# A change to a kernel

A Trainium2 kernel in Tile for eight cores. Each change is traced through the code before it is run; then its result is given, and at the end why.

## The inputs

From the reference program:

~~~python
kernel_name = 'mk_seq_postln_d1_jaxref_r4_91a93c'
~~~

The reference program's inputs, by name, type and shape, before any split over the cores:

~~~text
L0_attn_x: bfloat16 [16, 512, 256]
L0_attn_Wq: bfloat16 [256, 256]
L0_attn_Wk: bfloat16 [256, 256]
L0_attn_Wv: bfloat16 [256, 256]
L0_attn_gq: bfloat16 [16]
L0_attn_gk: bfloat16 [16]
L0_attn_Wo: bfloat16 [256, 256]
L0_attn_bo: bfloat16 [256]
L0_attn_ln_w: bfloat16 [256]
L0_attn_ln_b: bfloat16 [256]
L0_ffn_ln_gamma: bfloat16 [256]
L0_ffn_ln_beta: bfloat16 [256]
L0_ffn_mu: bfloat16 [256, 16, 16]
L0_ffn_scale: bfloat16 [1]
L0_ffn_w1: bfloat16 [16, 256, 64]
L0_ffn_b1: bfloat16 [16, 64]
L0_ffn_w2: bfloat16 [16, 64, 256]
L0_ffn_b2: bfloat16 [16, 256]
~~~

## The kernel

This version passes the check below. Parts that the changes do not touch are left out, as marked.

~~~python
import contextlib
import numpy as np
import ml_dtypes
from concourse import mybir, bass
from concourse.libnrt import get_dma_mask_from_physical, PhysicalAddress, logical_to_physical_core_id
A = mybir.ActivationFunctionType
O = mybir.AluOpType
X = mybir.AxisListType.X
BF = mybir.dt.bfloat16
F32 = mybir.dt.float32
THRESH = 0.29514
SHARP = 15.0
EPS = 1e-5
# ... lines 14 to 36 left out
class Counted:
    def __init__(self, eng):
        self.eng, self.cols = eng, 0
    def matmul(self, out, lhsT, rhs, **kw):
        self.cols += int(np.prod(rhs.shape[1:]))
        return self.eng.matmul(out, lhsT=lhsT, rhs=rhs, **kw)
    def transpose(self, out, in_, ident):
        self.cols += 128
        return self.eng.transpose(out, in_, ident)
def kernel(tc, ins, outs):
    nc = tc.nc
    I = {k.replace("L0_", ""): v for k, v in ins.items()}
    out = outs[0]
    x = I["attn_x"]
    V, S, G = nc.vector, nc.scalar, nc.gpsimd
    T = Counted(nc.tensor)
    ET_ = mybir.EngineType
    with contextlib.ExitStack() as es:
# ... lines 55 to 61 stand in the diff
        turn = {k: 0 for k in banks}
        def psum(kind, shape, dt):
            t = banks[kind][turn[kind] % 2]
            turn[kind] += 1
            n = int(np.prod(shape[1:]))
            ap = t[:] if dt == F32 else t[:].bitcast(dt)
            ap = ap[0:shape[0], 0:n]
            if len(shape) == 3:
                ap = ap.rearrange("p (a b) -> p a b", a=shape[1])
            elif len(shape) == 4:
                ap = ap.rearrange("p (a b c) -> p a b c", a=shape[1], b=shape[2])
            return ap
        def misc(shape, dt=F32):
            return psum("mi", shape, dt)
        def avt(shape, dt=F32):
            return psum("av", shape, dt)
        def big(shape, dt=F32):
            return psum("sc", shape, dt)
# ... lines 80 to 82 left out
        xt = [cp.tile([128, 4, 256], BF, name=f"x{b}") for b in range(2)]
# ... lines 84 to 87 left out
        wqk = cp.tile([128, 2, 512], BF, name="wqk")
        wv = cp.tile([128, 2, 256], BF, name="wv")
        wo = cp.tile([128, 2, 256], BF, name="wo")
        cols = cp.tile([128, 4], BF, name="cols")
        g16 = cp.tile([16, 2], BF, name="g16")
        nc.sync.dma_start(out=xt[0][:, 0:2, :], in_=xr[0][:, 0:2, :])
        S.dma_start(out=ct[:], in_=ctab[:, :])
        nc.sync.dma_start(out=wqk[:, :, 0:256], in_=I["attn_Wq"].rearrange("(k p) n -> p k n", p=128))
        S.dma_start(out=wqk[:, :, 256:512], in_=I["attn_Wk"].rearrange("(k p) n -> p k n", p=128))
        S.preload_act_table_set("natural_log_exp_and_others")
        with nc.allow_non_contiguous_dma(reason="small columns"):
            G.dma_start(out=cols[:, 0:2], in_=I["attn_ln_w"].rearrange("(k p) -> p k", p=128))
            G.dma_start(out=cols[:, 2:4], in_=I["attn_ln_b"].rearrange("(k p) -> p k", p=128))
            G.dma_start(out=g16[:, 0:1], in_=I["attn_gq"].rearrange("(p o) -> p o", o=1))
            G.dma_start(out=g16[:, 1:2], in_=I["attn_gk"].rearrange("(p o) -> p o", o=1))
        nc.sync.dma_start(out=xt[0][:, 2:4, :], in_=xr[0][:, 2:4, :])
# ... lines 104 to 106 left out
        nc.sync.dma_start(out=xt[1][:], in_=xr[1])
        nc.sync.dma_start_transpose(out=xTt[1][:], in_=x[1])
        wor = I["attn_Wo"].rearrange("(g q c d) n -> c q d g n", g=2, q=2, c=4, d=16)
        for c in range(4):
            for q in range(2):
                nc.sync.dma_start(out=wo[32 * c + 16 * q:32 * c + 16 * q + 16], in_=wor[c, q])
        rows = cp.tile([128, 3, 256], BF, name="rows")
        for i, k in enumerate(("attn_bo", "ffn_ln_gamma", "ffn_ln_beta")):
            nc.sync.dma_start(out=rows[:, i, :], in_=I[k].rearrange("(o d) -> o d", o=1).to_broadcast([128, 256]))
# ... lines 116 to 133 left out
        ident = ct[:, 0:128]
# ... lines 135 to 138 left out
        V.memset(epst[:], EPS)
        ones = cp.tile([128, 128], BF, name="ones")
        V.memset(ones[:], 1.0)
        mk = cp.tile([128, 6], F32, name="mk")
        V.tensor_copy(mk[:], ct[:, 256:262])
        colf = cp.tile([128, 4], F32, name="colf")
        mhalf = cp.tile([128, 8], F32, name="mhalf")
        G.memset(mhalf[:], -0.5)
        onesf = cp.tile([128, 128], F32, name="onesf")
        G.memset(onesf[:], 1.0)
# ... lines 149 to 151 left out
        for b in range(2):
            vp = cp.tile([128, 4, 2, 256], BF, name=f"vpad{b}")
            G.memset(vp[:].bitcast(U32), 0)
            vpad.append(vp)
        for b in range(2):
            h_ = cp.tile([128, 8, 32], BF, name=f"hbd{b}")
            G.memset(h_[:].bitcast(U32), 0)
            hbd.append(h_)
# ... lines 160 to 162 left out
        xb = [cp.tile([128, 4, 256], F32, name=f"xb{b}") for b in range(2)]
# ... lines 164 to 167 left out
        for k in range(2):
            for g in range(2):
                G.tensor_copy(wvp[:, k, 128 * g:128 * g + 128].rearrange("p (c q d) -> p q c d", c=4, q=2),
# ... lines 171 to 173 left out
        def newton(dst, src, n, pool=False):
            y = dst
            t = wk.tile([128, n], F32, name=f"nt{n}")
            V.tensor_scalar(y.bitcast(I32), src.bitcast(I32), 1, None, O.arith_shift_right)
            V.tensor_scalar(y.bitcast(I32), y.bitcast(I32), -1, 0x5F3759DF, O.mult, O.add)
            for _ in range(3):
                if pool:
                    G.tensor_tensor(t[:], y, y, O.mult)
                    G.tensor_tensor(t[:], t[:], src, O.mult)
                    G.tensor_scalar(t[:], t[:], -0.5, 1.5, O.mult, O.add)
                    G.tensor_tensor(y, t[:], y, O.mult)
                else:
                    V.tensor_tensor(t[:], y, y, O.mult)
                    V.scalar_tensor_tensor(t[:], t[:], -0.5, src, O.mult, O.mult)
                    V.scalar_tensor_tensor(y, t[:], 1.5, y, O.add, O.mult)
        def h16(ap):
            return ap.rearrange("p (h d) -> p h d", d=16)
        def prologue0():
            stats = cp.tile([128, 4, 6], F32, name="stats0")
            mv = cp.tile([128, 4, 2], F32, name="mv0")
            lv = cp.tile([128, 4], F32, name="lv0")
            rs = cp.tile([128, 4], F32, name="rs0")
            xh = wk.tile([128, 4, 256], BF, name="xh0", tag="t_xh", bufs=1)
            xnT = wk.tile([128, 2, 512], BF, name="xnT0", tag="t_xnT", bufs=1)
            sq = wk.tile([128, 4, 512], F32, name="sq0", tag="t_sq", bufs=1)
            ss = cp.tile([128, 128], F32, name="ss0")
            rn = cp.tile([128, 128], F32, name="rn0")
            qkh = wk.tile([128, 4, 512], BF, name="qkh0", tag="t_qkh", bufs=1)
            pqs = []
            def lnorm(h):
                for c in (2 * h, 2 * h + 1):
                    V.bn_stats(stats[:, c, :], xt[0][:, c, :])
                    V.bn_aggr(mv[:, c, :], stats[:, c, :])
                s2 = slice(2 * h, 2 * h + 2)
                S.activation(lv[:, s2], mv[:, s2, 1], A.Ln, bias=epst[:])
                S.activation(rs[:, s2], lv[:, s2], A.Exp, scale=-0.5)
                if h == 0:
                    V.tensor_copy(colf[:], cols[:])
            def project(h):
                for c in (2 * h, 2 * h + 1):
                    V.tensor_scalar(xh[:, c, :], xt[0][:, c, :], mv[:, c, 0:1], rs[:, c:c + 1], O.subtract, O.mult)
                for k in range(2):
                    tn = misc([128, 256], BF)
                    for ci in range(2):
                        T.transpose(tn[:, ci * 128:(ci + 1) * 128], xh[:, 2 * h + ci, k * 128:(k + 1) * 128], ident)
                    dst = xnT[:, k, h * 256:(h + 1) * 256]
                    if k == 0:
                        V.tensor_scalar(dst, tn[:], colf[:, 0:1], colf[:, 2:3], O.mult, O.add)
                    else:
                        S.activation(dst, tn[:], A.Identity, scale=colf[:, 1:2], bias=colf[:, 3:4])
                for ci in range(2):
                    c = 2 * h + ci
                    pq = (avt if h == 0 else misc)([128, 512])
                    for k in range(2):
                        T.matmul(pq[:], lhsT=xnT[:, k, c * 128:(c + 1) * 128], rhs=wqk[:, k, :], start=k == 0, stop=k == 1)
                    S.activation(sq[:, c, :], pq[:], A.Square)
                    pqs.append(pq)
            def norm(h):
                for c in (2 * h, 2 * h + 1):
                    V.tensor_reduce(ss[:, c * 32:(c + 1) * 32], h16(sq[:, c, :]), X, O.add)
                sl = slice(64 * h, 64 * h + 64)
                V.tensor_scalar_max(ss[:, sl], ss[:, sl], 1e-24)
                if h == 0:
                    S.activation(rn[:, sl], ss[:, sl], A.Ln)
                    S.activation(rn[:, sl], rn[:, sl], A.Exp, scale=-0.5)
                    S.preload_act_table(A.Sigmoid)
                else:
                    newton(rn[:, sl], ss[:, sl], 64)
                for ci in range(2):
                    c = 2 * h + ci
# ... lines 244 to 273 stand in the diff
                gm = cp.tile([128, 2], F32, name=f"gm{p}")
                V.tensor_scalar(gm[:], gc[:], mk[:, p:p + 1], None, O.mult)
                V.tensor_scalar(gqm[p][:], cu[:, 640:768], gm[:, 0:1], None, O.mult)
                V.tensor_scalar(gkm[p][:], cu[:, 640:768].rearrange("p (h d) -> p h d", d=16)[:, :, 0], gm[:, 1:2], None, O.mult)
        def values(b):
            for c2 in range(2):
                pg = misc([128, 2, 2, 8])
                for c in range(2):
                    cc = c2 * 2 + c
# ... lines 283 to 295 stand in the diff
                    sg = gk[:].rearrange("p c (h q) -> p c h q", q=2)[:, :, :, q].unsqueeze(3).to_broadcast([128, 2, 8, 16])
                    V.tensor_tensor(dst, sv, sg, O.mult)
                yield
        def gates(b):
            for g in range(2):
                pg = misc([128, 512])
                for p in range(2):
# ... lines 303 to 310 stand in the diff
            mv = cp.tile([128, 4, 2], F32, name="mv1")
            ve = cp.tile([128, 4], F32, name="ve1")
            rs = cp.tile([128, 4], F32, name="rs1")
            xh = wk.tile([128, 4, 256], BF, name="xh1", tag="t_xh", bufs=1)
            xhT = cp.tile([128, 4, 2, 128], BF, name="xhT1")
            xnT = wk.tile([128, 2, 512], BF, name="xnT1", tag="t_xnT", bufs=1)
# ... lines 317 to 358 stand in the diff
            t0 = th * 256
            sc = big([128, 2, 2, 256])
            for par in range(2):
                for jj in range(2):
                    j = jp * 2 + jj
                    T.matmul(sc[:, jj, par, :], lhsT=kT[b][par][32 * j:32 * j + 32, g, s * 128:(s + 1) * 128],
                             rhs=qT[b][par][32 * j:32 * j + 32, g, t0:t0 + 256], start=True, stop=True, tile_position=(32 * j, 0))
            rt = wk.tile([128, 2, 2, 256], BF, name="rt", tag="rt", bufs=14)
            S.activation(rt[:], sc[:], A.Sigmoid, scale=SHARP)
            return rt
        def gather(b, th, g, s, jp, rt):
            key = (b, th, g)
            if key not in avs:
                avs[key] = [avt([128, 512]), 0]
            av, n = avs[key]
            av = av[:, 0:256]
            for jj in range(2):
                for par in range(2):
                    c = 2 * jj + par
                    T.matmul(av[32 * c:32 * c + 32, :], lhsT=vpad[b][:, s, jp, g * 128 + 32 * c:g * 128 + 32 * c + 32],
                             rhs=rt[:, jj, par, :], start=n == 0, stop=n == 7, tile_position=(0, 32 * c))
            avs[key][1] = n + 1
            if n == 7:
                if g == 0:
                    st[b][f"coll{th}"] = cp.tile([128, 2, 256], BF, name=f"coll{b}{th}")
                V.tensor_tensor(st[b][f"coll{th}"][:, g, :], av[:], gs[b][:, g, th * 256:th * 256 + 256], O.mult)
        def post(b, th, tail=False):
            d = st[b]
            if th == 0:
                d["x1"] = cp.tile([128, 4, 256], F32, name=f"x1{b}")
                d["xn"] = cp.tile([128, 4, 256], BF, name=f"xn{b}")
# ... lines 390 to 428 stand in the diff
            if not dma:
                tp = misc([128, 2, 256], BF)
                for k in range(2):
                    for cc in range(2):
                        T.transpose(tp[:, k, cc * 128:(cc + 1) * 128], xu[:, cc, k * 128:(k + 1) * 128], ident)
                V.tensor_copy(d["xuT"][:, :, th * 256:th * 256 + 256], tp[:])
            else:
                for cc in range(2):
                    c = th * 2 + cc
                    nc.sync.dma_start_transpose(out=d["xuT"][:, :, c * 128:(c + 1) * 128], in_=xu[:, cc, :])
        def prep_mu():
# ... lines 440 to 445 stand in the diff
                    T.matmul(pn[:, sh:sh + 1], lhsT=m2[:, k, sh * 128:(sh + 1) * 128], rhs=ones[:, 0:1], start=k == 0, stop=k == 1)
            nm = wk.tile([128, 2], F32, name="nm")
# ... lines 448 to 459 stand in the diff
            yield
        def logT(dst, b, sh, stop=True):
            for k in range(2):
                T.matmul(dst, lhsT=mus[:, k, sh * 128:(sh + 1) * 128], rhs=st[b]["xuT"][:, k, :], start=k == 0, stop=stop and k == 1)
        def ffn_a(b, tail=False):
            d = st[b]
            xuT = d["xuT"]
            nr = wk.tile([128, 4], F32, name="nr")
            d["dr"] = dr = wk.tile([128, 4, 128], BF, name="dr")
            d["ncx"] = ncx = wk.tile([128, 2], F32, name="ncx")
            if tail:
                d["LT"] = LT = big([128, 2, 512])
                for sh in range(2):
                    logT(LT[:, sh, :], b, sh)
                V.tensor_reduce(ncx[:], LT[:], X, O.max, negate=True)
            else:
                for sh in range(2):
                    LT = misc([128, 512])
                    logT(LT[:], b, sh)
                    V.tensor_reduce(ncx[:, sh:sh + 1], LT[:], X, O.max, negate=True)
                    yield
            for c2 in range(2):
                L = misc([128, 2, 256])
                for c in range(2):
                    for k in range(2):
                        T.matmul(L[:, c, :], lhsT=xuT[:, k, (c2 * 2 + c) * 128:(c2 * 2 + c + 1) * 128], rhs=mus[:, k, :], start=k == 0, stop=k == 1)
                V.tensor_reduce(nr[:, c2 * 2:c2 * 2 + 2], L[:], X, O.max, negate=True)
                for c in range(2):
                    V.tensor_scalar(dr[:, c2 * 2 + c, :], ident, nr[:, c2 * 2 + c:c2 * 2 + c + 1], None, O.mult)
                yield
        def exp_mm(b, tail=False):
            d = st[b]
            if tail:
                LT = [d["LT"][:, 0, :], d["LT"][:, 1, :]]
            else:
                LT = []
                for sh in range(2):
                    t = misc([128, 512])
                    logT(t[:], b, sh)
                    LT.append(t[:])
            L2 = big([128, 2, 512])
            for sh in range(2):
                logT(L2[:, sh, :], b, sh, stop=False)
                T.matmul(L2[:, sh, :], lhsT=ones[:], rhs=d["dr"][:].rearrange("p c n -> p (c n)"), start=False, stop=True)
            d["LTs"], d["L2"] = LT, L2
        def exps(b):
            d = st[b]
            LT, L2 = d["LTs"], d["L2"]
            d["ET"] = wk.tile([128, 2, 512], BF, name="ET", bufs=1)
            d["CT"] = wk.tile([128, 2, 512], BF, name="CT", bufs=1)
            d["den"] = wk.tile([128, 2], F32, name="den")
            S.preload_act_table(A.Exp)
            for sh in range(2):
                S.activation(d["ET"][:, sh, :], LT[sh], A.Exp, bias=d["ncx"][:, sh:sh + 1], accum_out=d["den"][:, sh:sh + 1])
            S.activation(d["CT"][:], L2[:], A.Exp)
            S.preload_act_table(A.Sigmoid)
        def ffn_b(b, tail=False):
            d = st[b]
            ET, CT, den, xn = d["ET"], d["CT"], d["den"], d["xn"]
            rd = wk.tile([128, 2], F32, name="rd")
            E = wk.tile([128, 2, 4, 128], BF, name="E", bufs=1)
            V.reciprocal(rd[:], den[:])
            for sh in range(2):
                V.tensor_scalar(ET[:, sh, :], ET[:, sh, :], rd[:, sh:sh + 1], None, O.mult)
                if tail:
                    te = misc([128, 4, 128], BF)
                    for c in range(4):
                        T.transpose(te[:, c, :], ET[:, sh, c * 128:(c + 1) * 128], ident)
                    if sh == 0:
                        V.tensor_copy(E[:, sh], te[:])
                    else:
                        S.copy(E[:, sh], te[:])
            if not tail:
                nc.sync.dma_start_transpose(out=E[:].rearrange("p a c t -> p (a c) t"), in_=ET[:].rearrange("p a n -> p (a n)"))
            yield
            sT = wk.tile([128, 2, 256], BF, name="sT")
            for k in range(2):
                pst = misc([128, 256])
                for c in range(4):
                    T.matmul(pst[:].rearrange("p (a s) -> p a s", a=2), lhsT=xn[:, c, k * 128:(k + 1) * 128], rhs=E[:, :, c, :], start=c == 0, stop=c == 3)
                if tail and k == 1:
                    S.copy(sT[:, k, :], pst[:])
                else:
                    V.tensor_copy(sT[:, k, :], pst[:])
            yield
            hp = misc([128, 8, 32])
            T.matmul(hp[:].rearrange("p a b -> p (a b)"), lhsT=b1[:], rhs=sel8, start=True, stop=False, skip_group_check=True)
            for q in range(8):
                for k in range(2):
                    T.matmul(hp[:, q, :], lhsT=w1[:, k, 2 * q:2 * q + 2, :].rearrange("p a b -> p (a b)"), rhs=sT[:, k, 32 * q:32 * q + 32], start=False, stop=k == 1, skip_group_check=True)
            d["hp"] = hp
            cs = misc([128, 4])
            for c in range(4):
                for sh in range(2):
                    T.matmul(cs[:, c:c + 1], lhsT=CT[:, sh, c * 128:(c + 1) * 128], rhs=ones[:, 0:1], start=sh == 0, stop=sh == 1)
            d["rc"] = wk.tile([128, 4], F32, name="rc")
            V.reciprocal(d["rc"][:], cs[:])
            yield
        def erf(b):
            d = st[b]
            d["er"] = wk.tile([128, 8, 32], F32, name="er")
            S.activation(d["er"][:], d["hp"][:], A.Erf, scale=float(1.0 / np.sqrt(2.0)))
        def ffn_c(b, tail=False):
            d = st[b]
            er, hp, CT, rc, x1 = d["er"], d["hp"], d["CT"], d["rc"], d["x1"]
# ... lines 565 to 570 stand in the diff
            for q in range(8):
                r = 32 * (q % 4)
                T.matmul(so[r:r + 32, q // 4, :], lhsT=hbd[b][:, q, :], rhs=w2[:, q, :], start=False, stop=True, skip_group_check=True, tile_position=(0, r))
            sos = wk.tile([128, 2, 256], BF, name="sos")
# ... lines 575 to 596 stand in the diff
                r = arm.logical % 8
                if r == 0:
                    if slot == 0:
                        cc_.wait_entry_barrier(synchronizes=[every[b][:]])
                    cc_.wait_inc(cc_.sems[slot], 80, acquire=[every[b][:, :, c0 * 256:c1 * 256]])
                    continue
                dst = PhysicalAddress.from_phys(logical_to_physical_core_id(arm.logical - r))
                m = get_dma_mask_from_physical(int(arm) % 128, dst.phys)
                cc_.remote_dma(every[b][:, r - 1, c0 * 256:c1 * 256], fin[:, c0:c1, :].rearrange("p c d -> p (c d)"),
                               remote_sem=cc_.sems[slot], pid=dst.pnc, routing_id=dst.rid, dma_engine_mask=m)
        def store(b, c0, c1):
            fin = st[b]["fin"]
            nc.sync.dma_start(out=out[b].rearrange("(c p) d -> p c d", p=128)[:, c0:c1, :], in_=fin[:, c0:c1, :])
            for r in range(1, 8):
                nc.sync.dma_start(out=out[2 * r + b].rearrange("(c p) d -> p c d", p=128)[:, c0:c1, :],
                                  in_=every[b][:, r - 1, c0 * 256:c1 * 256].rearrange("p (c d) -> p c d", d=256))
        def run(gen):
            for _ in gen:
                pass
        def nx(gen):
            next(gen, None)
# ... lines 618 to 625 stand in the diff
        project(0)
        project(1)
        order = []
        for b in range(2):
            order += [(b, 0, g, s, jp) for g in range(2) for s in range(2) for jp in range(2)]
            order += [(b, 0, g, s, jp) for g in range(2) for s in range(2, 4) for jp in range(2)]
            order += [(b, 1, g, s, jp) for g in range(2) for s in range(4) for jp in range(2)]
        rts, done = {}, [0]
        def sc_(i):
            if i < 64:
                rts[i] = scores(*order[i])
        def av_(hi):
# ... lines 638 to 728 stand in the diff
        run(fb[1])
        erf(1)
        run(fc[1])
        with tc.collective(replica_groups=[list(range(8))], shared_outs=[every[1][:]], sems=2, stream="late") as cc_:
            send(cc_, 1, 0, 0, 2)
            send(cc_, 1, 1, 2, 4)
        store(1, 0, 2)
        store(1, 2, 4)
~~~

## The check

Each version is built for the chip and then run in the instruction-level simulator with its race detector on. The run must end, and the outputs must be finite and agree with the reference within bounds. A version can fail by a data race, a semaphore race, a deadlock, NaN or inf, wrong values, a read of memory that it has not written, or a refusal by the build. The simulator fills memory that was never written with NaN and refuses most reads of bytes that still belong to an earlier tile. Tile gives a tile its slot at its first write; tiles of one tag take their slots in the order in which the code first writes them, while other ready work may be reordered; a deadlock over slots is found when the kernel is built. The race detector takes semaphore waits and drains, with what follows from them, as order. Queue order serves between TensorE's matmuls and transposes, except in the row-tile case below; on another engine it does not order a compute instruction's write after an earlier compute instruction's read, whatever the distance. It also counts as data races, when nothing orders them, two engines on one PSUM bank and 32-partition quadrant, reads included; two matmuls from different row tiles of one tiling mode into one bank and quadrant; and two Pool instructions in which different Q7 cores both read or both write the same 16 partitions, the cores being counted from each operand's start partition. A wait on an engine's compute instruction covers its earlier compute instructions. Most reads of SBUF or PSUM bytes last written under another tensor's name are refused, padding included.

## Change 1, to the kernel above

~~~diff
--- before.py
+++ after.py
@@ -55,7 +55,7 @@
         cp = es.enter_context(tc.tile_pool(name="const", bufs=1))
         wk = es.enter_context(tc.tile_pool(name="work", bufs=2))
         ps = es.enter_context(tc.tile_pool(name="psum", bufs=1, space=bass.MemoryType.PSUM))
-        es.enter_context(tc.manual_schedule(engines={ET_.Activation, ET_.PE}))
+        es.enter_context(tc.manual_schedule(engines={ET_.Activation, ET_.PE, ET_.DVE, ET_.Pool}))
         banks = {"sc": [ps.tile([128, 1024], F32, name=f"sc{i}") for i in range(2)],
                  "av": [ps.tile([128, 512], F32, name=f"av{i}") for i in range(2)],
                  "mi": [ps.tile([128, 512], F32, name=f"mi{i}") for i in range(2)]}
@@ -244,30 +244,31 @@
                     V.tensor_tensor(h16(qkh[:, c, :]), h16(pqs[2 * h + ci][:]),
                                     rn[:, c * 32:(c + 1) * 32].unsqueeze(2).to_broadcast([128, 32, 16]), O.mult)
             def back(h):
-                if h == 0:
-                    tq, tk = big([128, 2, 256], BF), big([128, 2, 256], BF)
-                else:
-                    tq, tk = avt([128, 2, 256], BF), avt([128, 2, 256], BF)
+                new = big if h == 0 else misc
+                tg = []
                 for g in range(2):
-                    for ci in range(2):
-                        T.transpose(tq[:, g, ci * 128:(ci + 1) * 128], qkh[:, 2 * h + ci, g * 128:(g + 1) * 128], ident)
-                    for ci in range(2):
-                        T.transpose(tk[:, g, ci * 128:(ci + 1) * 128], qkh[:, 2 * h + ci, 256 + g * 128:256 + (g + 1) * 128], ident)
+                    tq = new([128, 2, 256], BF)
+                    tg.append(tq)
+                    for w in range(2):
+                        for ci in range(2):
+                            T.transpose(tq[:, w, ci * 128:(ci + 1) * 128], qkh[:, 2 * h + ci, w * 256 + g * 128:w * 256 + (g + 1) * 128], ident)
                 yield
                 for g in range(2):
                     for p in range(2):
                         dk = kT[0][p][:, g, h * 256:(h + 1) * 256]
-                        V.tensor_scalar(dk, tk[:, g, :], mk[:, p:p + 1], mk[:, 4 + p:5 + p], O.mult, O.add)
+                        V.tensor_scalar(dk, tg[g][:, 1, :], mk[:, p:p + 1], mk[:, 4 + p:5 + p], O.mult, O.add)
                     for p in range(2):
                         dq = qT[0][p][:, g, h * 256:(h + 1) * 256]
-                        if h == 0:
-                            S.activation(dq, tq[:, g, :], A.Identity, scale=mk[:, p:p + 1], bias=mk[:, 2 + p:3 + p])
+                        if h == 0 and g == 0:
+                            S.activation(dq, tg[g][:, 0, :], A.Identity, scale=mk[:, p:p + 1], bias=mk[:, 2 + p:3 + p])
                         else:
-                            V.tensor_scalar(dq, tq[:, g, :], mk[:, p:p + 1], mk[:, 2 + p:3 + p], O.mult, O.add)
+                            V.tensor_scalar(dq, tg[g][:, 0, :], mk[:, p:p + 1], mk[:, 2 + p:3 + p], O.mult, O.add)
+                    yield
             return lnorm, project, norm, back
         def gate_consts():
-            pg = avt([128, 2])
+            pg = misc([128, 2])
             T.matmul(pg[:], lhsT=cu[0:16, 512:640], rhs=g16[:], start=True, stop=True)
+            yield
             gc = cp.tile([128, 2], F32, name="gc")
             V.tensor_copy(gc[:], pg[:])
             for p in range(2):
@@ -283,13 +284,13 @@
                     for g in range(2):
                         for p in range(2):
                             T.matmul(pg[:, c, g, :], lhsT=kT[b][p][:, g, cc * 128:(cc + 1) * 128], rhs=gkm[p][:], start=p == 0, stop=p == 1)
-                gk = wk.tile([128, 2, 16], F32, name="gk")
-                V.tensor_copy(gk[:], pg.rearrange("p c g h -> p c (g h)"))
                 pv = misc([128, 2, 256])
                 for c in range(2):
                     cc = c2 * 2 + c
                     for k in range(2):
                         T.matmul(pv[:, c, :], lhsT=xTt[b][:, k, cc * 128:(cc + 1) * 128], rhs=wvp[:, k, :], start=k == 0, stop=k == 1)
+                gk = wk.tile([128, 2, 16], F32, name="gk")
+                V.tensor_copy(gk[:], pg.rearrange("p c g h -> p c (g h)"))
                 for q in range(2):
                     dst = vpad[b][:, c2 * 2:c2 * 2 + 2, q, :].rearrange("p c (h q d) -> p c h q d", q=2, d=16)[:, :, :, q, :]
                     sv = pv.rearrange("p c (h q d) -> p c h q d", q=2, d=16)[:, :, :, q, :]
@@ -303,8 +304,10 @@
                     T.matmul(pg[:], lhsT=gqm[p][:], rhs=qT[b][p][:, g, :], start=p == 0, stop=p == 1)
                 V.tensor_copy(gs[b][:, g, :], pg[:])
                 yield
+        def resid(b):
             for c in range(4):
                 G.tensor_tensor(xb[b][:, c, :], xt[b][:, c, :], rows[:, 0, :], O.add)
+                yield
         def prologue1():
             b = 1
             stats = cp.tile([128, 4, 6], F32, name="stats1")
@@ -317,42 +320,61 @@
             for c in range(4):
                 V.bn_stats(stats[:, c, :], xt[b][:, c, :])
                 V.bn_aggr(mv[:, c, :], stats[:, c, :])
+                if c == 1:
+                    yield
             V.tensor_scalar(ve[:], mv[:, :, 1], EPS, None, O.add)
             G.tensor_tensor(rs[:], ve[:], mhalf[:, 0:4], O.pow)
             yield
             for c in range(4):
-                G.tensor_scalar(xh[:, c, :], xt[b][:, c, :], mv[:, c, 0:1], rs[:, c:c + 1], O.subtract, O.mult)
+                V.tensor_scalar(xh[:, c, :], xt[b][:, c, :], mv[:, c, 0:1], rs[:, c:c + 1], O.subtract, O.mult)
             nc.sync.dma_start_transpose(out=xhT[:].rearrange("p c k t -> p (c k) t"), in_=xh[:].rearrange("p c d -> p (c d)"))
             yield
             for k in range(2):
-                G.tensor_scalar(xnT[:, k, :].rearrange("p (c t) -> p c t", c=4), xhT[:, :, k, :], colf[:, k:k + 1], colf[:, 2 + k:3 + k], O.mult, O.add)
+                V.tensor_scalar(xnT[:, k, :].rearrange("p (c t) -> p c t", c=4), xhT[:, :, k, :], colf[:, k:k + 1], colf[:, 2 + k:3 + k], O.mult, O.add)
+            yield
             ss = cp.tile([128, 128], F32, name="ss1")
             rn = cp.tile([128, 128], F32, name="rn1")
             qr = wk.tile([128, 4, 512], F32, name="qr1", tag="t_sq", bufs=1)
             qkh = wk.tile([128, 4, 512], BF, name="qkh1", tag="t_qkh", bufs=1)
             qkT = cp.tile([128, 4, 4, 128], BF, name="qkT1")
-            for c in range(4):
-                pq = misc([128, 512])
-                for k in range(2):
-                    T.matmul(pq[:], lhsT=xnT[:, k, c * 128:(c + 1) * 128], rhs=wqk[:, k, :], start=k == 0, stop=k == 1)
-                V.tensor_copy(qr[:, c, :], pq[:])
-                sq = wk.tile([128, 512], BF, name="sq1")
-                G.tensor_tensor(sq[:], qr[:, c, :], qr[:, c, :], O.mult)
-                V.tensor_reduce(ss[:, c * 32:(c + 1) * 32], h16(sq[:]), X, O.add)
-                yield
-            for h in range(2):
+            sqs = {}
+            def red(c):
+                V.tensor_reduce(ss[:, c * 32:(c + 1) * 32], h16(sqs[c][:]), X, O.add)
+            def norm_h(h):
                 hs = slice(64 * h, 64 * h + 64)
                 V.tensor_scalar_max(ss[:, hs], ss[:, hs], 1e-24)
-                newton(rn[:, hs], ss[:, hs], 64, True)
+                newton(rn[:, hs], ss[:, hs], 64)
+            def mul_h(h):
                 for c in (2 * h, 2 * h + 1):
                     V.tensor_tensor(h16(qkh[:, c, :]), h16(qr[:, c, :]),
                                     rn[:, c * 32:(c + 1) * 32].unsqueeze(2).to_broadcast([128, 32, 16]), O.mult)
                 cs = slice(2 * h, 2 * h + 2)
                 nc.sync.dma_start_transpose(out=qkT[:, cs].rearrange("p c k t -> p (c k) t"), in_=qkh[:, cs, :].rearrange("p c d -> p (c d)"))
+            def split_h(h):
+                cs = slice(2 * h, 2 * h + 2)
                 for p in range(2):
                     for (dst, off, cc) in ((kT, 2, 4), (qT, 0, 2)):
-                        eng = G if p == 0 else V
-                        eng.tensor_scalar(dst[b][p][:, :, 256 * h:256 * h + 256].rearrange("p g (c t) -> p c g t", c=2), qkT[:, cs, off:off + 2, :], mk[:, p:p + 1], mk[:, cc + p:cc + p + 1], O.mult, O.add)
+                        V.tensor_scalar(dst[b][p][:, :, 256 * h:256 * h + 256].rearrange("p g (c t) -> p c g t", c=2), qkT[:, cs, off:off + 2, :], mk[:, p:p + 1], mk[:, cc + p:cc + p + 1], O.mult, O.add)
+            for c in range(4):
+                pq = misc([128, 512])
+                for k in range(2):
+                    T.matmul(pq[:], lhsT=xnT[:, k, c * 128:(c + 1) * 128], rhs=wqk[:, k, :], start=k == 0, stop=k == 1)
+                if c > 0:
+                    red(c - 1)
+                V.tensor_copy(qr[:, c, :], pq[:])
+                sqs[c] = wk.tile([128, 512], BF, name="sq1")
+                G.tensor_tensor(sqs[c][:], qr[:, c, :], qr[:, c, :], O.mult)
+                yield
+            red(3)
+            norm_h(0)
+            mul_h(0)
+            yield
+            norm_h(1)
+            mul_h(1)
+            yield
+            split_h(0)
+            yield
+            split_h(1)
             yield
         avs = {}
         def scores(b, th, g, s, jp):
@@ -390,39 +412,54 @@
                 d["xuT"] = cp.tile([128, 2, 512], BF, name=f"xuT{b}")
             coll = d[f"coll{th}"]
             xu = wk.tile([128, 2, 256], BF, name="xu")
+            py = misc([128, 2, 256])
+            for cc in range(2):
+                for g in range(2):
+                    T.matmul(py[:, cc, :], lhsT=coll[:, g, cc * 128:(cc + 1) * 128], rhs=wo[:, g, :], start=g == 0, stop=g == 1)
+            yield
+            z = wk.tile([128, 2, 256], F32, name="z")
+            stt = wk.tile([128, 2, 6], F32, name="stt")
+            mv = wk.tile([128, 2, 2], F32, name="mvz")
+            vv = wk.tile([128, 2, 2], F32, name="vv")
+            rr = wk.tile([128, 2, 2], F32, name="rr")
+            for cc in range(2):
+                V.tensor_tensor(z[:, cc, :], py[:, cc, :], xb[b][:, th * 2 + cc, :], O.add)
+                V.bn_stats(stt[:, cc, :], z[:, cc, :])
+                V.bn_aggr(mv[:, cc, :], stt[:, cc, :])
+            V.tensor_scalar(vv[:, :, 0], mv[:, :, 1], EPS, None, O.add)
+            V.tensor_scalar(vv[:, :, 1], mv[:, :, 1], 1.0 + EPS, EPS * EPS, O.mult, O.add)
+            G.tensor_tensor(rr[:], vv[:], mhalf[:, 0:4].rearrange("p (a b) -> p a b", a=2), O.pow)
+            yield
+            xg = wk.tile([128, 2, 256], F32, name="xg", bufs=1)
+            sq = wk.tile([128, 2], F32, name="sqs")
+            rn = wk.tile([128, 2], F32, name="rn2")
+            for cc in range(2):
+                V.scalar_tensor_tensor(xg[:, cc, :], z[:, cc, :], mv[:, cc, 0:1], rows[:, 1, :], O.subtract, O.mult)
             for cc in range(2):
                 c = th * 2 + cc
-                py = misc([128, 256])
-                for g in range(2):
-                    T.matmul(py[:], lhsT=coll[:, g, cc * 128:(cc + 1) * 128], rhs=wo[:, g, :], start=g == 0, stop=g == 1)
-                z = wk.tile([128, 256], F32, name="z")
-                V.tensor_tensor(z[:], py[:], xb[b][:, c, :], O.add)
-                stt = wk.tile([128, 6], F32, name="stt")
-                mv = wk.tile([128, 2], F32, name="mvz")
-                V.bn_stats(stt[:], z[:])
-                V.bn_aggr(mv[:], stt[:])
-                vv = wk.tile([128, 2], F32, name="vv")
-                V.tensor_scalar(vv[:, 0:1], mv[:, 1:2], EPS, None, O.add)
-                V.tensor_scalar(vv[:, 1:2], mv[:, 1:2], 1.0 + EPS, EPS * EPS, O.mult, O.add)
-                rr = wk.tile([128, 2], F32, name="rr")
-                G.tensor_tensor(rr[:], vv[:], mhalf[:, 0:2], O.pow)
-                xg = wk.tile([128, 256], F32, name="xg")
-                V.scalar_tensor_tensor(xg[:], z[:], mv[:, 0:1], rows[:, 1, :], O.subtract, O.mult)
                 xn = d["xn"][:, c, :]
-                V.scalar_tensor_tensor(xn, xg[:], rr[:, 1:2], rows[:, 2, :], O.mult, O.add)
-                junk = wk.tile([128, 256], F32, name="junk")
-                sq = wk.tile([128, 1], F32, name="sqs")
+                V.scalar_tensor_tensor(xn, xg[:, cc, :], rr[:, cc, 1:2], rows[:, 2, :], O.mult, O.add)
+                junk = wk.tile([128, 256], BF, name="junk")
                 if tail:
-                    S.activation(junk[:], xn, A.Square, accum_out=sq[:])
+                    S.activation(junk[:], xn, A.Square, accum_out=sq[:, cc:cc + 1])
                 else:
-                    V.scalar_tensor_tensor(junk[:], xn, 1.0, xn, O.mult, O.mult, accum_out=sq[:])
-                V.tensor_scalar_max(sq[:], sq[:], 1e-24)
-                rn = wk.tile([128, 1], F32, name="rn2")
-                G.tensor_tensor(rn[:], sq[:], mhalf[:, 0:1], O.pow)
-                V.tensor_scalar(xu[:, cc, :], xn, rn[:], None, O.mult)
-                G.tensor_scalar(d["x1"][:, c, :], z[:], mv[:, 0:1], rr[:, 0:1], O.subtract, O.mult)
+                    V.scalar_tensor_tensor(junk[:], xn, 1.0, xn, O.mult, O.mult, accum_out=sq[:, cc:cc + 1])
+            V.tensor_scalar_max(sq[:], sq[:], 1e-24)
+            G.tensor_tensor(rn[:], sq[:], mhalf[:, 0:2], O.pow)
+            yield
+            for cc in range(2):
+                c = th * 2 + cc
+                V.tensor_scalar(xu[:, cc, :], d["xn"][:, c, :], rn[:, cc:cc + 1], None, O.mult)
+                if not tail:
+                    G.tensor_scalar(d["x1"][:, c, :], z[:, cc, :], mv[:, cc, 0:1], rr[:, cc, 0:1], O.subtract, O.mult)
+            d["xu"] = xu
+            if tail:
+                nb = wk.tile([128, 2], F32, name="nb")
+                V.scalar_tensor_tensor(nb[:], mv[:, :, 0], -1.0, rr[:, :, 0], O.mult, O.mult)
                 yield
-            d["xu"] = xu
+                for cc in range(2):
+                    S.activation(d["x1"][:, th * 2 + cc, :], z[:, cc, :], A.Identity, scale=rr[:, cc, 0:1], bias=nb[:, cc:cc + 1])
+            yield
         def post_t(b, th, dma=False):
             d = st[b]
             xu = d["xu"]
@@ -440,6 +477,7 @@
             V.tensor_copy(sclf[:], scl[:])
             m2 = wk.tile([128, 2, 256], BF, name="m2")
             G.tensor_tensor(m2[:], mu[:], mu[:], O.mult)
+            yield
             pn = misc([128, 2])
             for sh in range(2):
                 for k in range(2):
@@ -448,12 +486,14 @@
             V.tensor_scalar_max(nm[:], pn[:], 1e-24)
             rm = wk.tile([128, 2], F32, name="rm")
             G.tensor_tensor(rm[:], nm[:], mhalf[:, 0:2], O.pow)
+            yield
             V.tensor_scalar(rm[:], rm[:], sclf[:], None, O.mult)
-            yield
             dg = wk.tile([128, 2, 128], F32, name="dgm")
+            for sh in range(2):
+                V.tensor_scalar(dg[:, sh, :], ident, rm[:, sh:sh + 1], None, O.mult)
+            yield
             pr = misc([128, 256])
             for sh in range(2):
-                V.tensor_scalar(dg[:, sh, :], ident, rm[:, sh:sh + 1], None, O.mult)
                 T.matmul(pr[:, sh * 128:(sh + 1) * 128], lhsT=onesf[:], rhs=dg[:, sh, :], start=True, stop=True)
             for k in range(2):
                 V.tensor_tensor(mus[:, k, :], mu[:, k, :], pr[:], O.mult)
@@ -565,6 +605,7 @@
             for i in range(2):
                 V.scalar_tensor_tensor(hbd[b][64 * i:64 * i + 64, :, 16 * i:16 * i + 16], er[64 * i:64 * i + 64, :, 16 * i:16 * i + 16], 1.0,
                                        hp[64 * i:64 * i + 64, :, 16 * i:16 * i + 16], O.add, O.mult)
+            yield
             so = misc([128, 2, 256])
             for sh in range(2):
                 T.matmul(so[:, sh, :], lhsT=sel16[:, sh * 128:(sh + 1) * 128], rhs=b2[:], start=sh == 0, stop=False, skip_group_check=True)
@@ -575,22 +616,27 @@
             V.tensor_scalar(sos[:], so[:], 0.5, None, O.mult)
             yield
             d["fin"] = fin = cp.tile([128, 4, 256], BF, name=f"fin{b}")
-            for c in range(4):
-                po = avt([128, 256]) if tail and c % 2 else misc([128, 256])
-                for sh in range(2):
-                    T.matmul(po[:], lhsT=CT[:, sh, c * 128:(c + 1) * 128], rhs=sos[:, sh, :], start=sh == 0, stop=sh == 1)
-                z = wk.tile([128, 256], F32, name="z2")
-                V.scalar_tensor_tensor(z[:], po[:], rc[:, c:c + 1], x1[:, c, :], O.mult, O.add)
-                stt = wk.tile([128, 6], F32, name="stt2")
-                mv = wk.tile([128, 2], F32, name="mvz2")
-                V.bn_stats(stt[:], z[:])
-                V.bn_aggr(mv[:], stt[:])
-                vv = wk.tile([128, 1], F32, name="vv2")
-                V.tensor_scalar(vv[:], mv[:, 1:2], EPS, None, O.add)
-                rr = wk.tile([128, 1], F32, name="rr2")
-                G.tensor_tensor(rr[:], vv[:], mhalf[:, 0:1], O.pow)
-                V.tensor_scalar(fin[:, c, :], z[:], mv[:, 0:1], rr[:], O.subtract, O.mult)
+            for h in range(2):
+                po = misc([128, 2, 256])
+                for ci in range(2):
+                    c = 2 * h + ci
+                    for sh in range(2):
+                        T.matmul(po[:, ci, :], lhsT=CT[:, sh, c * 128:(c + 1) * 128], rhs=sos[:, sh, :], start=sh == 0, stop=sh == 1)
+                z = wk.tile([128, 2, 256], F32, name="z2")
+                stt = wk.tile([128, 2, 6], F32, name="stt2")
+                mv = wk.tile([128, 2, 2], F32, name="mvz2")
+                vv = wk.tile([128, 2], F32, name="vv2")
+                rr = wk.tile([128, 2], F32, name="rr2")
+                for ci in range(2):
+                    c = 2 * h + ci
+                    V.scalar_tensor_tensor(z[:, ci, :], po[:, ci, :], rc[:, c:c + 1], x1[:, c, :], O.mult, O.add)
+                    V.bn_stats(stt[:, ci, :], z[:, ci, :])
+                    V.bn_aggr(mv[:, ci, :], stt[:, ci, :])
+                V.tensor_scalar(vv[:], mv[:, :, 1], EPS, None, O.add)
+                G.tensor_tensor(rr[:], vv[:], mhalf[:, 0:2], O.pow)
                 yield
+                for ci in range(2):
+                    V.tensor_scalar(fin[:, 2 * h + ci, :], z[:, ci, :], mv[:, ci, 0:1], rr[:, ci:ci + 1], O.subtract, O.mult)
         def send(cc_, b, slot, c0, c1):
             fin = st[b]["fin"]
             for arm in tc.SwitchCoreId([ET_.Pool], n=128):
@@ -618,8 +664,10 @@
         warm = cp.tile([128, 512], BF, name="warm")
         V.memset(warm[:].bitcast(U32), 0)
         wp = big([128, 2, 512])
-        for i in range(9):
-            T.matmul(wp[:, i % 2, :], lhsT=warm[:, 0:128], rhs=warm[:], start=True, stop=True)
+        def heat(n):
+            for i in range(n):
+                T.matmul(wp[:, i % 2, :], lhsT=warm[:, 0:128], rhs=warm[:], start=True, stop=True)
+        heat(9)
         lnorm, project, norm, back = prologue0()
         lnorm(0)
         lnorm(1)
@@ -638,91 +686,83 @@
             while done[0] < min(hi, 64):
                 gather(*order[done[0]], rts.pop(done[0]))
                 done[0] += 1
-        def nothing():
-            pass
-        def spin(n, dst=None):
+        def spin(n, dst):
             for _ in range(n):
                 nc.tensor.matmul(dst, lhsT=warm[:, 0:128], rhs=warm[:, 0:256], start=False, stop=True, skip_group_check=True)
-        p1 = prologue1()
-        nx(p1)
-        nx(p1)
-        for i in range(20):
-            T.matmul(wp[:, i % 2, :], lhsT=warm[:, 0:128], rhs=warm[:], start=True, stop=True)
+        def idle_av():
+            if done[0] < 64:
+                key = order[done[0]][:3]
+                bank = avs[key][0] if key in avs else banks["av"][turn["av"] % 2][:]
+            else:
+                bank = banks["av"][turn["av"] % 2][:]
+            return bank[:, 256:512]
+        heat(20)
         norm(0)
         b0 = back(0)
         nx(b0)
         nx(b0)
+        spin(12, banks["av"][1][:, 256:512])
         sc_(0)
-        norm(1)
+        nx(b0)
         plan = {}
         def at(slot, fn, *args):
             plan.setdefault(slot, []).append((fn, args))
-        v0, v1, ga0, ga1, pm = values(0), values(1), gates(0), gates(1), prep_mu()
-        bk = back(1)
+        def seq(gen, *slots):
+            for i in slots:
+                at(i, nx, gen)
+        at(0, norm, 1)
+        gcs = gate_consts()
+        seq(gcs, 2, 3)
+        p1 = prologue1()
+        seq(p1, 2, 3, 5, 11)
+        seq(back(1), 5, 5, 6)
+        v0, v1 = values(0), values(1)
+        seq(v0, 7, 9)
+        seq(resid(0), 6, 7, 8, 9)
+        seq(gates(0), 11, 12)
+        seq(p1, 14, 16, 18, 20, 22, 24, 27, 30)
+        seq(resid(1), 22, 23, 24, 25)
+        pm = prep_mu()
+        seq(pm, 12, 17, 19, 21)
         po = {(b, th): post(b, th, (b, th) == (1, 1)) for b in range(2) for th in range(2)}
+        seq(po[0, 0], 22, 23, 25, 28)
+        at(28, post_t, 0, 0, True)
+        seq(v1, 32, 33)
+        seq(gates(1), 34, 35)
+        seq(po[0, 1], 36, 37, 39, 41)
+        at(42, post_t, 0, 1)
         fa = [ffn_a(0), ffn_a(1, True)]
         fb = [ffn_b(0), ffn_b(1, True)]
         fc = [ffn_c(0), ffn_c(1, True)]
-        at(0, gate_consts)
-        at(5, nx, bk)
-        at(5, nx, bk)
-        for i in (8, 9, 10, 11, 12):
-            at(i, nx, p1)
-        at(12, nx, v0)
-        at(13, nx, v0)
-        at(14, nx, ga0)
-        at(15, nx, ga0)
-        at(15, nx, ga0)
-        at(17, nx, pm)
-        at(19, nx, pm)
-        at(21, nx, po[0, 0])
-        at(22, nx, po[0, 0])
-        at(22, nx, po[0, 0])
-        at(23, post_t, 0, 0, True)
-        at(27, nx, v1)
-        at(28, nx, v1)
-        for i in (29, 30, 30):
-            at(i, nx, ga1)
-        at(35, nx, po[0, 1])
-        at(36, nx, po[0, 1])
-        at(36, nx, po[0, 1])
-        at(41, post_t, 0, 1)
-        for i in (43, 44, 45, 46, 46):
-            at(i, nx, fa[0])
-        at(48, exp_mm, 0)
-        at(48, exps, 0)
-        at(48, nx, fb[0])
-        at(51, nx, po[1, 0])
-        at(52, nx, po[1, 0])
-        at(52, nx, po[1, 0])
-        at(53, post_t, 1, 0, True)
-        at(54, nx, fb[0])
-        at(56, nx, fb[0])
-        at(57, erf, 0)
-        at(59, nx, fc[0])
-        for i in (61, 62, 63, 63):
-            at(i, nx, fc[0])
+        seq(fa[0], 44, 45, 46, 47)
+        at(49, exp_mm, 0)
+        at(49, exps, 0)
+        seq(fb[0], 50, 53, 55)
+        at(56, erf, 0)
+        seq(po[1, 0], 51, 52, 54, 57)
+        at(58, post_t, 1, 0, True)
+        seq(fc[0], 57, 58, 60, 62, 63)
         for i in range(64):
-            early = []
-            for fn, args in early:
-                fn(*args)
             sc_(i + 1)
             T.cols = 0
             for fn, args in plan.get(i, []):
                 fn(*args)
-            if i >= 14 and i % 2 == 0:
-                av_(min(i, 4 * (i - 13)))
-            key = order[done[0] - 1][:3] if done[0] else None
-            if key and avs[key][1] < 8 and T.cols < 500:
-                spin(2 if T.cols < 250 else 1, avs[key][0][:, 256:512])
-            elif i < 5:
-                spin(3, banks["av"][1][:, 256:512])
+            if i >= 10 and i % 2 == 0:
+                n0 = done[0]
+                av_(min(i, 4 * (i - 9)))
+            need = 560 if i < 10 else 330
+            if T.cols < need:
+                spin(-(-(need - T.cols) // 256), idle_av())
         with tc.collective(replica_groups=[list(range(8))], shared_outs=[every[0][:]], sems=1) as cc_:
             send(cc_, 0, 0, 0, 4)
         store(0, 0, 4)
         av_(64)
+        nx(po[1, 1])
+        nx(po[1, 1])
+        nx(po[1, 1])
+        nx(po[1, 1])
+        post_t(1, 1)
         run(po[1, 1])
-        post_t(1, 1)
         run(fa[1])
         exp_mm(1, True)
         exps(1)
~~~

### Trace

1. Hunks in order.
 - `manual_schedule` also takes DVE and Pool.
 - `back`: one bank per g (`tg`), `misc` for h=1, and a yield per g. `gate_consts` moves to `misc` and becomes a generator.
 - `values`: the `gk` copy moves below the `pv` matmuls. `gates` loses its Pool adds to `resid`.
 - `prologue1`: more yields, Pool work moved to DVE, and helpers `red`, `norm_h`, `mul_h`, `split_h`.
 - `post`: both cc in one tile, four yields (five in the tail), `xg` with bufs=1, a bf16 `junk`, and ACT writing `x1` in the tail.
 - `prep_mu`: yields moved.
 - `ffn_c`: an extra yield, and chunk pairs in one `misc` bank.
 - Driver: `heat`, `idle_av`, a new slot plan, gathers from i=10, tail calls unrolled.

2. Can fixing four engines to code order make a cycle? Every data dependency runs forward in code order, so only slot reuse could point backward. For each tag, no backward edge arises if the last use of the old tile precedes the first write of the new one that needs its slot.
 - `t_xh`: `xh0` ends in `project(1)`; `xh1` is written in slot 5. `t_xnT`: `xnT1` is written in slot 11.
 - `t_sq`: `sq0` ends at `norm(1)`, slot 0; `qr1` starts in slot 14.
 - `t_qkh`: `back(1)` transposes in slot 5; `qkh1` is written in slot 22.
 - `sq1` (2 slots): trip c=2 runs `red(1)` and then writes into the slot of `sqs[0]`, which `red(0)` read in trip 1. Trip 3 has `red(2)` before its write, into the slot of `sqs[1]`, already read in trip 2.
 - `xg` is used inside one step. `z`, `vv`, `rr` and `xu` have two slots, and the `post` generators do not overlap: 22–28, 36–42, 51–58, tail.
 - `ET`, `CT`, `E` of b=0 end by slot 62; those of b=1 start after the loop.
 No backward edge is visible.

3. Does `rt` with 14 buffers hold the backlog? In slot 10 `sc_(11)` is issued before the first `av_`, so tiles 0..11 are live: 12. `av_(min(10, 4))` retires 4; slot 11 adds tile 12, giving 9. Slot 12 has `av_(min(12, 12))`, and from then the lag is small. It fits.

4. Do the step counts match the yields? `prologue1` has 2 + 1 + 1 + 4 + 4 = 12 and gets 4 + 8 = 12 calls. `back` has three: `b0` is advanced twice before `sc_(0)` and once after; `back(1)` gets 5, 5, 6. `prep_mu` has four (12, 17, 19, 21). `post` has four. `ffn_a(0)` has four, `ffn_b(0)` three. `ffn_c` has four yields plus a closing part and gets five calls (57, 58, 60, 62, 63), so the last `fin` halves are written in slot 63, before `send`. All match.

5. Do readers follow producers? `sc_(0)` reads g=0, first half, written by the second `nx(b0)`. Index 4 (g=1) is issued at i=3, after the third. Index 8 (s=2) is issued at i=7, after `back(1)` finishes in slot 6. Index 32 is issued at i=31, after `split_h(1)` in slot 30.
 `gkm` is written in slot 3, `values(0)` runs in 7 and 9, and the first gather is in slot 10. The first n==7 is index 11, in slot 12; `gs[0]` is written in 11 and 12 and the plan runs before `av_`. Index 15 is gathered in slot 16, so both halves of `coll` exist before `post` in 22. For b=1, `v1` runs in 32 and 33 and index 32 is gathered in slot 34; `gs[1]` is ready in 35 and index 43 is gathered in 44. Index 47 is gathered in 48, before 51. `resid(0)` ends in 9 and `resid(1)` in 25, ahead of their `post` reads. `mus` is complete in 21, before 44. These close.

6. A `misc` bank is silently reused after two turns. Which values live across a yield?
 - `pqs[2:4]`, in both banks, are read by `norm(1)` in slot 0; the next `misc` is `gate_consts` in slot 2.
 - Its `pg` is read in slot 3; nothing takes a bank between.
 - `back(1)` takes both banks in 5 and reads the second in 6; the next taker is `values` in 7.
 - `values` holds `pg` and `pv` together, two banks, both read in the step.
 - `py`: 22 to 23, 36 to 37, 51 to 52. Slots 22 and 23 otherwise hold only p1 normalisation and `resid`. `ffn_b(0)` runs in 50 and 53, outside.
 - `hp` and `cs` are taken in 55; `hp` is read by `erf` in 56 and `ffn_c` in 57; `so` is taken only in 58.
 - `exp_mm` and `exps` share slot 49.
 No live bank is overwritten.

7. Packed accumulation: `py[:, cc, :]` and `po[:, ci, :]` put two groups in one bank. The Trainium skill's PSUM page says a `first_mm` clears bits and not data across the bank. Each group ends (`stop=g == 1`, `stop=sh == 1`) before the next begins, so the first half's sum stays.

8. Can `spin` spoil a gather? It writes only `bank[:, 256:512]` with `start=False` and zero `warm`, while `gather` uses `av[:, 0:256]`. It clears no bits. The columns were written earlier by the 512-wide `pqs` matmuls, so adding zero is finite; after a gather's start the bits there are clear and zeros overwrite. For i<10, `turn["av"]` is 2, which names av0, whose `pq` was read by `norm(0)`. At done=16 the next group has no entry and the bank is again av0; its DVE reader at index 11 is earlier, and Tile orders same-bank accesses within a tensor. Spin is not a different row tile.

9. Is there a PSUM collision in `back(0)`? DVE reads `tg[0][:, 1, :]` and ACT reads `tg[0][:, 0, :]`, now in one bank. The skill's PSUM page counts even read against read as a collision. Both are views of one `ps` tile, and Tile serialises any same-bank pair of two engines within a tensor, reads included. The same serialisation covers PE filling `tg` beside earlier readers. It closes.

10. Operand legality. Pool gets only SBUF operands: `vv`, `mhalf`, `z`, `m2`. `rr` and the rearranged `mhalf[:, 0:4]` are both [128, 2, 2]. The bf16 `junk` goes to SBUF with an fp32 `accum_out=sq[:, cc:cc + 1]`, so the sum itself is not low precision. Each new DVE operation has at most one PSUM tensor, and the new SBUF pairs all start at partition 0.

11. Tail: four `nx(po[1, 1])` reach the yield after `nb`, with `d["xu"]` set; `post_t` then transposes, and `run` writes `x1` by ACT as z·rr − mean·rr, the same value. `x1` is read only in `ffn_c`. `send` now sits in fixed Pool order after slot 63. Core r=0 waits on peers whose sends need their own earlier work and the entry barrier of the eight cores, each core's part in which precedes its own wait; no circle forms. How the collective's own instructions meet a manually scheduled Pool lies outside the printed lines.

12. Weighing: each slot, bank and generator count closes. The riskiest new access is the shared bank in `back(0)`, closed by Tile's same-bank ordering; next is `py` held across a yield, closed by slots 22 and 23 having no other `misc`. The remaining doubt is Pool in fixed order with the collective. The forecast is that the version passes.

Verdict before the run: it passes the check (chance of passing: 80 in 100).

### Result

The version passed the check.

## Why change 1 passed

A near version produced NaN or inf:

~~~text
concourse.bass_interp.WorkerFailure: Worker process crashed during simulation: 1 (exit code 1), 2 (exit code 1), 3 (exit code 1), 4 (exit code 1), 5 (exit code 1), 6 (exit code 1), 7 (exit code 1), 8 (exit code 1)
Worker 1 raised bass_rust.NonfiniteError: sc1_106 has 67 nan elements, 0.2044677734375%
(The other workers' errors are in this exception's `raised`, and on stderr.)
~~~

From that version to this one:

~~~diff
--- before.py
+++ after.py
@@ -245,24 +245,23 @@
                                     rn[:, c * 32:(c + 1) * 32].unsqueeze(2).to_broadcast([128, 32, 16]), O.mult)
             def back(h):
-                if h == 0:
-                    tq, tk = big([128, 2, 256], BF), big([128, 2, 256], BF)
-                else:
-                    tq, tk = misc([128, 2, 256], BF), misc([128, 2, 256], BF)
+                new = big if h == 0 else misc
+                tg = []
                 for g in range(2):
-                    for ci in range(2):
-                        T.transpose(tq[:, g, ci * 128:(ci + 1) * 128], qkh[:, 2 * h + ci, g * 128:(g + 1) * 128], ident)
-                    for ci in range(2):
-                        T.transpose(tk[:, g, ci * 128:(ci + 1) * 128], qkh[:, 2 * h + ci, 256 + g * 128:256 + (g + 1) * 128], ident)
+                    tq = new([128, 2, 256], BF)
+                    tg.append(tq)
+                    for w in range(2):
+                        for ci in range(2):
+                            T.transpose(tq[:, w, ci * 128:(ci + 1) * 128], qkh[:, 2 * h + ci, w * 256 + g * 128:w * 256 + (g + 1) * 128], ident)
                 yield
                 for g in range(2):
                     for p in range(2):
                         dk = kT[0][p][:, g, h * 256:(h + 1) * 256]
-                        V.tensor_scalar(dk, tk[:, g, :], mk[:, p:p + 1], mk[:, 4 + p:5 + p], O.mult, O.add)
+                        V.tensor_scalar(dk, tg[g][:, 1, :], mk[:, p:p + 1], mk[:, 4 + p:5 + p], O.mult, O.add)
                     for p in range(2):
                         dq = qT[0][p][:, g, h * 256:(h + 1) * 256]
                         if h == 0 and g == 0:
-                            S.activation(dq, tq[:, g, :], A.Identity, scale=mk[:, p:p + 1], bias=mk[:, 2 + p:3 + p])
+                            S.activation(dq, tg[g][:, 0, :], A.Identity, scale=mk[:, p:p + 1], bias=mk[:, 2 + p:3 + p])
                         else:
-                            V.tensor_scalar(dq, tq[:, g, :], mk[:, p:p + 1], mk[:, 2 + p:3 + p], O.mult, O.add)
+                            V.tensor_scalar(dq, tg[g][:, 0, :], mk[:, p:p + 1], mk[:, 2 + p:3 + p], O.mult, O.add)
                     yield
             return lnorm, project, norm, back
@@ -716,5 +715,5 @@
         seq(gcs, 2, 3)
         p1 = prologue1()
-        seq(p1, 2, 3, 5, 11, 13)
+        seq(p1, 2, 3, 5, 11)
         seq(back(1), 5, 5, 6)
         v0, v1 = values(0), values(1)
~~~

The place that broke in the near version is `back(0)`, whose transposed tiles live in the two `sc` banks across a yield. `big` takes turns: `wp` has sc0, the first `big` in `back` sc1, the second sc0, and `sc_(0)` sc1 again. The driver issues `sc_(0)` before the third `nx(b0)`, which handles g=1.

The near version kept `tq` for both g in sc1. `sc_(0)` therefore overwrote `tq[:, 1, :]` before g=1 was read, and Tile keeps that code order, so the read took fp32 scores as bf16. The message fits: 67 NaN at 0.2044677734375% means 32768 elements, which is one [128, 256] view of sc1. Half of those are low halves of fp32 words; if their bits are near random, about 16384/256 = 64 have an all-ones exponent. In the printed code the only view of that size in sc1 that is read after `sc_(0)` is `tq[:, 1, :]`, by the g=1 `V.tensor_scalar`. The other changed line, `seq(p1, 2, 3, 5, 11, 13)`, moves only steps that take no `sc` bank.

The present version puts one g in each bank with `tq = new([128, 2, 256], BF)` inside the g loop. `tg[0]` (sc1) is fully read in the second `nx(b0)`, before `sc_(0)`. `tg[1]` (sc0) is read in the third, before `sc_(1)` takes sc0. The deciding rule is in the code: `t = banks[kind][turn[kind] % 2]` reuses a bank with no check that its old value is finished.

On a chip. No chip run of this version is shown, and a pass in the simulator leaves that open.

The trace in hindsight. The forecast was right, but the decisive risk was never tested. Step 6 asks which values live across a yield for `misc` alone; the same question for `big` was skipped, although `tg[1]` outlives `sc_(0)`. Step 9 treated the sc banks only as a collision, and for `sc_(0)` step 5 followed what it reads, `kT` and `qT`, but not the bank it writes.

Step 12 claims more than was checked in "each slot, bank and generator count closes": no step counted the `big` turns sc0, sc1, sc0, sc1, although that count does close. Its "riskiest new access is the shared bank in `back(0)`" names the right bank but the wrong danger: the danger is overwriting by `sc_(0)`, not ACT beside DVE.

The recounted yields, `rt` backlog and slot numbers of the other steps hold. The run settles step 11's doubt about Pool order and the collective in the simulator.

To carry over. When a yield is put between reads of tiles from a rotating set of PSUM banks, count the turns of every kind of bank, and check that each value still unread at the yield survives what the driver issues before resuming.
